# A change to a kernel

A Trainium2 kernel in raw Bass. Each change is traced through the code before it is run; then its result is given, and at the end why.

## The inputs

From the reference program:

~~~python
kernel_name = 'mk_adj_resnorm_d4_adj_r2_b1cbf4'
~~~

The reference program's inputs, by name, type and shape:

~~~text
x: float32 [8, 1024, 128]
adj: float32 [1024, 1024]
L0_gnn_W: float32 [128, 128]
L0_gnn_b_lin: float32 [128]
L0_gnn_b: float32 [128]
L1_gnn_W1: float32 [256, 128]
L1_gnn_b1: float32 [256]
L1_gnn_g1: float32 [256]
L1_gnn_be1: float32 [256]
L1_gnn_W2: float32 [128, 256]
L1_gnn_b2: float32 [128]
L1_gnn_g2: float32 [128]
L1_gnn_be2: float32 [128]
L2_gnn_W: float32 [3, 128, 128]
L2_gnn_bias: float32 [128]
L3_gnn_W: float32 [128, 128]
L3_gnn_a: float32 [256, 1]
~~~

## The kernel

This version passes the check below. Parts that the changes do not touch are left out, as marked.

~~~python
from contextlib import ExitStack
import concourse.bass as bass
from concourse import mybir
P = 128
EPS = 1e-5
DOWN = 2.0 ** -30
BIG = 1e30
NCONST = 7
CLAMP = 1e20
ARENA = 85
WS = P + 4
F32, F32R, BF16 = mybir.dt.float32, mybir.dt.float32r, mybir.dt.bfloat16
ALU, ACT = mybir.AluOpType, mybir.ActivationFunctionType
EQ = ALU.is_equal
class Batch:
    def __init__(self, b, n, p, count):
        self.b, self.n, self.p = b, n, p
        known = isinstance(b, int)
        self.prev = not known or b >= 1
        self.cur = not known or 0 <= b < count
        self.nxt = not known or b < count - 1
        self.index = b if known else None
def before(eng, count, body):
    body(Batch(-1, -1, 1, count))
def batches(eng, count, body):
    body(Batch(0, 0, 0, count))
    later_batches(eng, count, body)
def later_batches(eng, count, body):
    with eng.Fori(0, (count - 2) // 2) as i:
        body(Batch(i * 2 + 1, i, 1, count))
        body(Batch(i * 2 + 2, i + 1, 0, count))
    body(Batch(count - 1, (count - 1) // 2, 1, count))
def after(eng, count, body):
    body(Batch(count, count // 2, 0, count))
def for_batches(eng, count, body):
    before(eng, count, body)
    batches(eng, count, body)
    after(eng, count, body)
def graph_layers(nc, a, out):
    B, N, C = a["x"].shape
    NT = N // P
    HT = NT // 2
    HN = N // 2
    HB = a["w1t"].shape[1] // P
    assert C == P and NT == 8 and HB == 2 and B % 2 == 0
    with ExitStack() as ctx:
        def sb(name, shape, dt=F32):
            return ctx.enter_context(nc.sbuf_tensor(name, shape, dt))
        def sem(name):
            return ctx.enter_context(nc.semaphore(name))
        X = sb("X", [P, B, NT, C])
        AT = sb("AT", [P, NT, N], F32R)
        agHL = sb("agHL", [P, 2, N], F32R)
        G = sb("G", [P, NT, N], BF16)
# ... lines 55 to 84 left out
        with nc.sbuf_tensor("spare", [P, 4, N], F32) as spare:
            pass
        with nc.sbuf_tensor("FR", [P, 2, 2, N], F32R) as FR, nc.sbuf_tensor("arena", [P, ARENA * 256], F32) as arena:
            pass
        H = sb("H", [P, 4, NT, HN], F32R)
        sb("H_rest", [P, (ARENA - 48) * 256])
        def region(kb, size_kb):
            return arena[:, int(kb * 256):int((kb + size_kb) * 256)]
# ... lines 93 to 99 left out
        def attention_regions(xT_kb, hN_kb, width, T_kb, U_kb, PT_kb, PT_step, OT_kb, Y_kb):
            return (region(xT_kb, 4), region(hN_kb, width / 16).rearrange("p (q t c) -> p q t c", q=2, c=width),
                    region(T_kb, 16).rearrange("p (q n) -> p q n", q=4), region(U_kb, 8).rearrange("p (q n) -> p q n", q=2),
                    region(PT_kb, 2 * PT_step).rearrange("p (q n) -> p q n", q=2)[:, :, 0:NT * HN].rearrange(
                        "p q (m n) -> p q m n", m=NT),
                    region(OT_kb, 4).rearrange("p (q n) -> p q n", q=2),
                    region(Y_kb, 4).rearrange("p (q t c) -> p q t c", q=2, c=C))
        REG = {0: attention_regions(8, 12, C, 20, 36, 44, 16, 76, 80), 3: attention_regions(56, 60, WS, 68.25, 16, 0, 24, 40, 44)}
        scol = REG[3][1][:, :, :, C:WS]
        SJ = [dinvb[:], spare[:, 0]]
        U3 = [region(16, 4), region(20, 4), spare[:, 1], spare[:, 2]]
        xs = region(48, 8).rearrange("p (q t c) -> p q t c", q=2, c=C)
        Z1f = region(0, 84)
        DU = agHL[:, 0].rearrange("p (t n) -> p t n", t=NT)
# ... lines 114 to 121 left out
        def ps(name, shape):
            return ctx.enter_context(nc.psum_tensor(name, shape, F32))
        psS = [ps("psS0", [P, N]), ps("psS1", [P, N])]
# ... lines 125 to 142 left out
        dc_ok, a_ps, a_y, a_bn, a_mv, a_l, a_ln, a_step, a_nw, e_x, e_x4 = (
            sem(n) for n in "dc_ok a_ps a_y a_bn a_mv a_l a_ln a_step a_nw e_x e_x4".split())
        def att_semaphores(tag, own):
            names = ("zero_done w_done exp_done tr_done pt_done pv_done ot_done back_done bn_done lnexp_done newt_done "
                     "norm_done hn_ps hn_ok nm_ok rs_ok mv_ok l_ok newt_step y0_ok").split() + own.split()
            sems = {n: sem(f"{tag}_{n}") for n in names}
            sems["x_in"] = [sem(f"{tag}_x_in{i}") for i in range(2)]
            return sems
        A0 = att_semaphores("l0", "scores_done ht_ps hi_ok lo_ok")
        A3 = att_semaphores("l3", "leak_done xt_ps xt_ok u_ok sb_ps sj_ok res_ok norm_act norm_dve")
        A3["out_ok"] = [sem(f"l3_out_ok{i}") for i in range(2)]
        block = ctx.enter_context(nc.Block())
        def v4(t):
            return t.rearrange("p (t c) -> p t c", c=C)
        def xrow(b, t):
            return X2[:, bass.ds(b * N + t * C, C)]
        def zrow(h, b, c0, n):
            return Z1f[:, bass.ds(b * N + ((1 - h) * 48 * 256 + c0), n)]
        def slot(b):
            return region(48 + 4 * b, 4)
        def h_bank(t):
            return psS[t % 4 // 2][:, t % 2 * HN:(t % 2 + 1) * HN]
        def a_bank(i):
            return psS[1][:, i % 2 * HN:(i % 2 + 1) * HN]
        def last_norm(eng, op, q, r, sem_x):
            for t in {4: (0, 1), 5: (2, 3), 6: (4, 5), 7: (6, 7)}.get(r, ()):
                i = q * NT + t
                if t == 0:
                    eng.wait_ge(a_nw, 2)
                    alone(eng)
                n = op(X[:, 4 + q, t, :], rstdg[:, 1, i:i + 1], nbiasg[:, 1, i:i + 1])
                if t == NT - 1:
                    n.then_inc(sem_x, 1)
        def xall(b):
            return X2[:, bass.ds(b * N, N)]
        def parts(k):
            return FR[:, B % 2] if k.index == B else agHL
        def alone(eng):
            eng.sem_inc(gate, 1)
        BACK_AT, Y_AT, LN_EXP_AT, REFINE_AT, NORM_AT = (1, 5), (2, 6), (3, 6), (5, 7), (5, 7)
        def first_pe(pe):
            A = A0
            xT, hN, T, U, PT, OT, Y = REG[0]
            def scores(q, r, s):
                hi, lo = FR[:, q, 0], FR[:, q, 1]
                cs = slice(r * P, (r + 1) * P)
                for ch in range(2):
                    o = psS[r % 2][:, ch * HN:(ch + 1) * HN]
                    cc = slice(ch * HN, (ch + 1) * HN)
                    nc.tensor.matmul(o, hi[:, cs], hi[:, cc], start=True, stop=False)
                    nc.tensor.matmul(o, hi[:, cs], lo[:, cc], start=False, stop=False)
                    mm = nc.tensor.matmul(o, lo[:, cs], hi[:, cc], start=False, stop=True)
                mm.then_inc(A["scores_done"], 1)
            def body(k):
                b, p = k.b, k.p
                for r in range(NT):
# ... lines 199 to 259 left out
                    if r in (3, 4):
# ... lines 261 to 270 left out
                        nc.tensor.matmul(psB[:], w0[:], xtS[:, 1 - p, (r - 3) * HN:(r - 2) * HN],
                                         start=True, stop=True).then_inc(A["ht_ps"], 1)
                    if r in (6, 7):
                        pe.wait_ge(h32_ok, b * 2 + 4)
# ... lines 275 to 283 left out
        def first_act(act):
            A = A0
            xT, hN, T, U, PT, OT, Y = REG[0]
            def aux(b, p, r, cur):
                if r in (3, 4):
                    if cur is False and r == 3:
# ... lines 290 to 301 left out
            def ln_exp(b, r):
                h = LN_EXP_AT.index(r)
                half_no = b * 2 - 2 + h
                act.wait_ge(A["mv_ok"], half_no + 1)
                nc.scalar.activation(newt[:, h, 0, 0:HT], mv[:, h, 0:HT, 1], ACT.Ln,
                                     bias=epsc[:]).then_inc(A["l_ok"], 1)
                act.wait_ge(A["l_ok"], half_no + 1)
                nc.scalar.activation(newt[:, h, 1, 0:HT], newt[:, h, 0, 0:HT], ACT.Exp,
                                     scale=-0.5).then_inc(A["lnexp_done"], 1)
            def body(k):
                b, p = k.b, k.p
                for r in range(NT):
# ... lines 314 to 326 left out
                    if k.prev and r == 0 or k.cur and r >= 1:
# ... lines 328 to 331 left out
                        for half in range(2):
                            act.wait_ge(A["tr_done"], s * 2 - 1 + half)
                            nc.scalar.copy(PT[:, hq, half * HT:(half + 1) * HT, j * P:(j + 1) * P],
                                           v4(psT[half][:])).then_inc(A["pt_done"], 1)
                    if k.cur:
                        i = p * NT + r
                        act.wait_ge(A["nm_ok"], b * NT + r + 1)
# ... lines 339 to 342 left out
                    if k.prev and r in (0, 4):
                        h = 1 if r else 0
                        half_no = b * 2 - 2 + h
                        act.wait_ge(A["pv_done"], half_no + 1)
                        nc.scalar.copy(OT[:, h, :], psO[:]).then_inc(A["ot_done"], 1)
                    if k.prev and r in NORM_AT:
                        h = NORM_AT.index(r)
                        half_no = b * 2 - 2 + h
                        act.wait_ge(A["newt_done"], half_no + 1)
                        alone(act)
                        for t in range(HT):
                            n = nc.scalar.activation(xrow(b - 1, h * HT + t), Y[:, h, t, :], ACT.Identity,
# ... lines 355 to 365 left out
                    if k.index == -1 and r == NT - 1:
                        aux(b, p, NT - 1, False)
                    if k.index == B and r == 0:
                        act.wait_ge(dinv_ok, 1)
# ... lines 370 to 374 left out
        def first_dve(dve):
            A = A0
            xT, hN, T, U, PT, OT, Y = REG[0]
            def body(k):
                b, p = k.b, k.p
                for r in range(NT):
# ... lines 381 to 389 left out
                    if k.index == B and r == 1:
                        dve.wait_ge(db_ps, 1)
                        nc.vector.tensor_copy(dinvb[:], psS[0][:]).then_inc(dinvb_ok, 1)
                        scaled_lo(dve, 0, 0)
                    t_now = T[:, r % 4, :]
                    if k.cur:
                        if k.index == 0:
                            dve.wait_ge(g_cast, r + 1)
                        dve.wait_ge(A["scores_done"], s + 1)
                        nc.vector.scalar_tensor_tensor(U[:, r % 2, :], psS[r % 2][:], 0.0, G[:, r, :], EQ,
                                                       ALU.max).then_inc(A["zero_done"], 1)
                        if k.prev or r >= 4:
                            dve.wait_ge(A["tr_done"], s * 2 - 6)
                        dve.wait_ge(A["zero_done"], s + 1)
                        alone(dve)
                        nc.vector.tensor_tensor_reduce(t_now, psS[r % 2][:], U[:, r % 2, :], 1.0 / (DOWN * DOWN), -3e38,
                                                       ALU.subtract, ALU.max,
                                                       rowmax[:, i:i + 1]).then_inc(A["w_done"], 1)
                    if k.nxt and r in (4, 5):
                        cs = slice((r - 4) * HN, (r - 3) * HN)
                        dve.wait_ge(A["hi_ok"], b * 2 + r - 1)
# ... lines 411 to 430 left out
        def half_rows(dve, A, Y, b, h):
            alone(dve)
            for t in range(HT):
                y = nc.vector.scalar_tensor_tensor(Y[:, h, t, :], psB[:, t * P:(t + 1) * P],
                                                   rsum[:, h * HT + t:h * HT + t + 1], xrow(b, h * HT + t),
                                                   ALU.mult, ALU.add)
            y.then_inc(A["y0_ok"], 1)
            dve.wait_ge(A["y0_ok"], b * 2 + h + 1)
        def half_stats(dve, A, Y, half_no, h):
            for t in range(HT):
                nc.vector.bn_stats(stats[:, h, t, :], Y[:, h, t, :]).then_inc(A["bn_done"], 1)
            dve.wait_ge(A["bn_done"], half_no * HT + HT)
            alone(dve)
            for t in range(HT):
                m = nc.vector.bn_aggr(mv[:, h, t, :], stats[:, h, t, :])
            m.then_inc(A["mv_ok"], 1)
        def half_refine(dve, A, half_no, h):
            dve.wait_ge(A["lnexp_done"], half_no + 1)
            refine(dve, mv[:, h, 0:HT, 1], mv[:, h, 0:HT, 0], newt[:, h, :, 0:HT], rstd[:, h, 0:HT],
                   nbias[:, h, 0:HT], A["newt_step"], half_no, A["newt_done"])
        def pair_bank(index, i):
            if index == B and i == 3:
                return psS[0][:, 0:2 * P]
            return psO[:, i % 2 * 2 * P:(i % 2 + 1) * 2 * P]
        def last_pe(pe):
            A = A3
            xT, hN, T, U, PT, OT, Y = REG[3]
            def back(b, h):
                for t in range(HT):
                    tr = nc.tensor.transpose(psB[:, t * P:(t + 1) * P], OT[:, h, t * P:(t + 1) * P], ident[:])
                tr.then_inc(A["back_done"], 1)
            def values_and_scores(bank, tiles):
                for j, t in enumerate(tiles):
                    mm = nc.tensor.matmul(bank[:, j * WS:(j + 1) * WS], xT[:, t * P:(t + 1) * P], w3a[:],
                                          start=True, stop=True)
                mm.then_inc(A["hn_ps"], 1)
            def body(k, steps=range(NT)):
                b, p = k.b, k.p
                for r in steps:
                    s = b * NT + r
                    if k.prev and r == 0 or k.cur and r >= 1:
                        tile = (r - 1) % NT
                        pe.wait_ge(A["exp_done"], s)
                        for half in range(2):
                            if k.prev or r >= 2:
                                pe.wait_ge(A["pt_done"], s * 2 - 3 + half)
                            for m in range(HT):
# ... lines 478 to 481 left out
                    if k.prev and r == 3:
                        pe.wait_ge(A["ot_done"], b * 4)
                        if k.nxt:
                            pe.wait_ge(A["hn_ok"], b * 3 + 4)
                        else:
                            pe.wait_ge(A["y0_ok"], b * 2 - 1)
                        back(b - 1, 1)
                    if k.nxt and r == 2:
                        pe.wait_ge(A["xt_ok"], b * 2 + 4)
                        values_and_scores(psB, (6, 7))
                    if k.nxt and r in (3, 4):
                        if k.prev and r == 3:
                            pe.wait_ge(A["leak_done"], b * NT)
                        values_and_scores(psS[1 - p][:, (r - 3) * HN:(r - 2) * HN], range(3 * r - 9, 3 * r - 6))
                    if k.nxt and r == 5:
                        pe.wait_ge(A["hn_ok"], b * 3 + 6)
                        for t in range(NT):
                            tr = nc.tensor.transpose(psS[1 - p][:, t * P:(t + 1) * P],
                                                     scol[:, 1 - p, t, 2:3].broadcast_to([P, P]), ident[:])
                        tr.then_inc(A["sb_ps"], 1)
                    if k.cur and r == 7:
                        pe.wait_ge(A["ot_done"], b * 4 + 2)
                        if k.prev:
# ... lines 505 to 507 left out
                        back(b, 0)
                    if k.cur and r >= 3 or k.prev and r <= 2:
                        u = (r - 3) % NT
                        pair, part = u // 2, u % 2
                        bb, q = (b, p) if r >= 3 else (b - 1, 1 - p)
                        o = pair_bank(k.index, pair)
                        if part == 0:
                            pe.wait_ge(A["pt_done"], bb * 16 + 4 * pair + 4)
                            if k.index == B and pair == 3:
                                pe.wait_ge(A["leak_done"], (B - 1) * NT)
                            elif pair or k.prev:
                                pe.wait_ge(A["ot_done"], bb * 4 + pair)
                            if pair == 0:
# ... lines 521 to 525 left out
                        if part:
                            mm.then_inc(A["pv_done"], 1)
                    if k.nxt and r == 0:
                        pe.wait_ge(A["x_in"][1 - p], (k.n + (1 if p else 0)) * 16 + 16)
                        if k.prev:
                            pe.wait_ge(A["y0_ok"], b * 2 - 1)
                        elif k.cur:
                            pe.wait_ge(A["hn_ok"], b * 3 + 1)
                    if k.nxt and r == 1:
                        pe.wait_ge(A["xt_ok"], b * 2 + 3)
                    if k.nxt and r in (0, 1):
                        for t in range(HT):
                            tr = nc.tensor.transpose(psB[:, t * P:(t + 1) * P],
                                                     xs[:, 1 - p, r * HT + t, :], ident[:])
                        tr.then_inc(A["xt_ps"], 1)
            return body
        def last_act(act):
            A = A3
            xT, hN, T, U, PT, OT, Y = REG[3]
            def exponential(b, p, r):
                act.wait_ge(A["w_done"], b * NT + r + 1)
                alone(act)
                i = p * NT + r
                nc.scalar.activation(T[:, r % 4, :], T[:, r % 4, :], ACT.Exp, bias=negmax[:, i:i + 1], scale=-1.0,
                                     accum_out=sums[:, i:i + 1]).then_inc(A["exp_done"], 1)
            def rows(b, h):
                act.wait_ge(A["back_done"], b * 2 + 1 + h)
                act.wait_ge(A["rs_ok"], b * 2 + 1 + h)
                act.wait_ge(A["out_ok"][h], b * 16 + 16)
                alone(act)
                for t in range(HT):
                    y = nc.scalar.activation(Y[:, h, t, :], psB[:, t * P:(t + 1) * P], ACT.Copy,
                                             scale=rsum[:, h * HT + t:h * HT + t + 1])
                y.then_inc(A["y0_ok"], 1)
            def ln_exp(half_no, h):
                act.wait_ge(A["mv_ok"], half_no + 1)
                nc.scalar.activation(newt[:, h, 0, 0:HT], mv[:, h, 0:HT, 1], ACT.Ln,
                                     bias=epsc[:]).then_inc(A["l_ok"], 1)
                act.wait_ge(A["l_ok"], half_no + 1)
                nc.scalar.activation(newt[:, h, 1, 0:HT], newt[:, h, 0, 0:HT], ACT.Exp,
                                     scale=-0.5).then_inc(A["lnexp_done"], 1)
            def pair(b, i, index):
                act.wait_ge(A["pv_done"], b * 4 + i + 1)
                nc.scalar.copy(OT[:, i // 2, i % 2 * 2 * P:(i % 2 + 1) * 2 * P],
                               pair_bank(index, i)).then_inc(A["ot_done"], 1)
            def values(b, q, n, bank, t0, t1):
                act.wait_ge(A["hn_ps"], b * 3 + n)
                nc.scalar.copy(hN[:, q, t0:t1, :],
                               bank[:, 0:(t1 - t0) * WS].rearrange("p (t c) -> p t c", c=WS)).then_inc(A["hn_ok"], 1)
            def body(k, steps=range(NT), with_exp=True):
                b, p = k.b, k.p
                for r in steps:
                    s = b * NT + r
                    if k.cur and with_exp:
                        exponential(b, p, r)
                    if k.prev and r == 3 and k.index != B:
                        rows(b - 1, 1)
                    if k.cur and r == 7 and k.index != B - 1:
                        rows(b, 0)
                    if k.prev and r in (1, 5):
                        ln_exp(b * 2 - 2 + r // 5, r // 5)
                    if k.prev and r == 0 or k.cur and r >= 1:
                        t = (r - 1) % NT
                        if t % 2 == 0 and k.prev:
                            act.wait_ge(A["pv_done"], b * 4 - 3 + t // 2)
                        for half in range(2):
                            act.wait_ge(A["tr_done"], s * 2 - 1 + half)
                            nc.scalar.copy(PT[:, t // HT, half * HT:(half + 1) * HT, t % HT * P:(t % HT + 1) * P],
                                           v4(psT[half][:])).then_inc(A["pt_done"], 1)
                    if k.prev and r == 0:
                        pair(b - 1, 2, k.index)
                    if k.prev and r == 2:
                        pair(b - 1, 3, k.index)
                    if k.nxt and r in (0, 1):
                        act.wait_ge(A["xt_ps"], b * 2 + 3 + r)
                        nc.scalar.copy(xT[:, r * HN:(r + 1) * HN], psB[:]).then_inc(A["xt_ok"], 1)
                    if k.nxt and r == 2:
                        values(b, 1 - p, 4, psB, 6, 8)
                    if k.nxt and r in (3, 4):
                        values(b, 1 - p, r + 2, psS[1 - p][:, (r - 3) * HN:(r - 2) * HN], 3 * r - 9, 3 * r - 6)
                    if k.cur and r in (4, 6):
                        pair(b, r // 2 - 2, k.index)
                    if k.nxt and r == 6:
                        act.wait_ge(A["sb_ps"], b + 2)
                        if k.prev:
                            act.wait_ge(A["u_ok"], b * NT)
                        nc.scalar.copy(SJ[1 - p], psS[1 - p][:]).then_inc(A["sj_ok"], 1)
            return body, exponential
        def last_dve(dve):
            A = A3
            xT, hN, T, U, PT, OT, Y = REG[3]
            def body(k, steps=range(NT)):
                b, p = k.b, k.p
                for r in steps:
                    s = b * NT + r
                    if k.cur:
                        if k.prev or r >= 4:
                            dve.wait_ge(A["tr_done"], s * 2 - 6)
                        if r == 0:
                            dve.wait_ge(A["sj_ok"], b + 1)
                        dve.wait_ge(A["u_ok"], s + 1)
                        alone(dve)
                        nc.vector.scalar_tensor_tensor(T[:, r % 4, :], psS[p][:], scol[:, p, r, 0:1], U3[r % 4],
                                                       ALU.add, ALU.min).then_inc(A["leak_done"], 1)
                    if k.cur and r >= 1 or k.prev and r == 0:
                        q, rl = (p, r - 1) if r else (1 - p, NT - 1)
                        dve.wait_ge(A["leak_done"], s)
                        alone(dve)
                        nc.vector.tensor_tensor_reduce(T[:, rl % 4, :], T[:, rl % 4, :], G[:, rl, :], 1.0, CLAMP, ALU.add,
                                                       ALU.min, negmax[:, q * NT + rl:q * NT + rl + 1]).then_inc(
                                                           A["w_done"], 1)
                    if k.prev and r in (2, 6):
                        h = r // 6
                        dve.wait_ge(A["res_ok"], b * 2 - 1 + h)
                        half_stats(dve, A, Y, b * 2 - 2 + h, h)
                    if k.prev and r == 2:
                        dve.wait_ge(A["exp_done"], b * NT)
                        nc.vector.reciprocal(rsum[:, HT:NT],
                                             sums[:, (1 - p) * NT + HT:(2 - p) * NT]).then_inc(A["rs_ok"], 1)
                    if k.cur and r == 6:
                        dve.wait_ge(A["exp_done"], b * NT + HT)
                        nc.vector.reciprocal(rsum[:, 0:HT], sums[:, p * NT:p * NT + HT]).then_inc(A["rs_ok"], 1)
                    if k.prev and r in (3, 7):
                        half_refine(dve, A, b * 2 - 2 + r // 7, r // 7)
            return body
        def degrees(dve):
            for t in range(NT):
                nc.vector.tensor_tensor_reduce(diag_tmp[:, t, :], G[:, t, t * P:(t + 1) * P], ident[:], 1.0, 0.0,
                                               ALU.mult, ALU.add, deg[:, 2, t:t + 1]).then_inc(diag_ok, 1)
            dve.wait_ge(diag_ok, NT)
            nc.vector.tensor_scalar(dcol[:], deg[:, 2, :], -1.0, 1.0, ALU.mult, ALU.add).then_inc(dc_ok, 1)
            nc.vector.scalar_tensor_tensor(deg[:, 3, :], deg[:, 2, :], float(N), deg[:, 1, :], ALU.add,
                                           ALU.add).then_inc(dg_ok, 1)
            dve.wait_ge(dg_ok, 1)
            nc.vector.tensor_tensor(deg[:, 3, :], deg[:, 3, :], deg[:, 0, :], ALU.subtract).then_inc(dg_ok, 1)
        def scaled_hi(act, b, p):
            act.wait_ge(A0["norm_done"], b * 2 + 2)
            alone(act)
            for t in range(NT):
                h = nc.scalar.activation(FR[:, p, 0, t * P:(t + 1) * P], xrow(b, t), ACT.Copy, scale=dinv[:, t:t + 1])
            h.then_inc(ahi_ok, 1)
        def scaled_lo(dve, b, p):
            dve.wait_ge(ahi_ok, b + 1)
            alone(dve)
            for t in range(NT):
                lo = nc.vector.scalar_tensor_tensor(FR[:, p, 1, t * P:(t + 1) * P], xrow(b, t), dinv[:, t:t + 1],
                                                    FR[:, p, 0, t * P:(t + 1) * P].bitcast(F32), ALU.mult,
                                                    ALU.subtract)
            lo.then_inc(alo_ok, 1)
        def refine(dve, var, mean, tmp, y_out, nb_out, step, turn, done, eps=EPS):
            y0, q, f = tmp[:, 1], tmp[:, 2], tmp[:, 3]
            nc.vector.tensor_tensor(q, y0, y0, ALU.mult).then_inc(step, 1)
            dve.wait_ge(step, turn * 4 + 1)
            nc.vector.scalar_tensor_tensor(f, var, eps, q, ALU.add, ALU.mult).then_inc(step, 1)
            dve.wait_ge(step, turn * 4 + 2)
            nc.vector.tensor_scalar(q, f, -0.5, 1.5, ALU.mult, ALU.add).then_inc(step, 1)
            dve.wait_ge(step, turn * 4 + 3)
            nc.vector.tensor_tensor(y_out, y0, q, ALU.mult).then_inc(step, 1)
            dve.wait_ge(step, turn * 4 + 4)
            nc.vector.scalar_tensor_tensor(nb_out, mean, -1.0, y_out, ALU.mult, ALU.mult).then_inc(done, 1)
        @block.sync
        def _(sp):
# ... lines 688 to 704 left out
            def l0(k):
                if k.nxt and k.index not in (-1, 0):
                    sp.wait_ge(A0["ht_ps"], k.b * 2)
                    sp.dma_start(xtS[:, 1 - k.p], xtin[:, bass.ds((k.b + 1) * N, N)]).then_inc(
                        A0["x_in"][1 - k.p], 16)
                if k.cur:
                    if k.index == 0:
                        sp.wait_ge(at_cast, NT)
                    else:
                        sp.wait_ge(xr_in, k.b * 16)
                    sp.dma_start(v4(xall(k.b)), xin[:, bass.ds(k.b * NT, NT), :]).then_inc(xr_in, 16)
            for_batches(sp, B, l0)
            def l3_load(b, q):
                sp.dma_start(xs[:, q].rearrange("p t c -> p (t c)"), xall(b)).then_inc(A3["x_in"][q], 16)
            def l3(k, load):
                if load:
                    if k.index is None:
                        sp.wait_ge(e_x4, 4)
                    else:
                        sp.wait_ge(e_x, 3) if k.index == 0 else sp.wait_ge(e_x4, 4)
                    sp.wait_ge(A3["xt_ps"], k.b * 2 + 2)
                    alone(sp)
                    l3_load(k.b + 2, k.p)
                if k.prev:
                    for h in range(2):
                        sp.wait_ge(A3["norm_done"], k.b * 2 - 1 + h)
                        alone(sp)
                        sp.dma_start(outv[:, bass.ds((k.b - 1) * NT + h * HT, HT), :], REG[3][6][:, h]).then_inc(
                            A3["out_ok"][h], 16)
            for b in range(2):
                sp.wait_ge(e_x, b + 1)
                l3_load(b, b)
            l3(Batch(0, 0, 0, B), True)
            with sp.Fori(0, (B - 4) // 2) as i:
                l3(Batch(i * 2 + 1, i, 1, B), True)
                l3(Batch(i * 2 + 2, i + 1, 0, B), True)
            for b in range(B - 3, B):
                l3(Batch(b, b // 2, b % 2, B), b < B - 2)
# ... lines 743 to 750 left out
            for h in range(2):
                sp.wait_ge(A3["out_ok"][h], 16 * (B + 1))
        @block.gpsimd
        def _(pool):
            U = REG[0][3]
            nc.gpsimd.memset(U[:, 0, 0:P], 1.0).then_inc(setup_ok, 1)
            nc.gpsimd.memset(epsc[:], EPS).then_inc(setup_ok, 1)
            nc.gpsimd.memset(one[:], 1.0).then_inc(setup_ok, 1)
            pool.wait_ge(setup_ok, 1)
            nc.gpsimd.affine_select(out=ident[:], in_=U[:, 0, 0:P], compare_op=EQ, fill=0.0, base=0,
                                    pattern=[[-1, P]], channel_multiplier=1).then_inc(ident_ok, 1)
            pool.wait_ge(ident_ok, 1)
            def a_plus_i(t):
                pool.wait_ge(at_cast, t + 1)
                dblk = AT[:, t, t * P:(t + 1) * P]
                nc.gpsimd.tensor_tensor(dblk, dblk.bitcast(F32), ident[:], ALU.add).then_inc(tri_ok, 1)
            def l0(k):
                for r in range(NT):
                    i = k.p * NT + r
                    if k.index == 0 and r == 1:
                        pool.wait_ge(consts_in, 16 * NCONST)
                        nc.gpsimd.tensor_copy(w1HL[:, 0, :], w1t[:]).then_inc(w1_ok, 1)
                        pool.wait_ge(w1_ok, 1)
                        nc.gpsimd.tensor_tensor(w1HL[:, 1, :], w1t[:], w1HL[:, 0, :].bitcast(F32),
                                                ALU.subtract).then_inc(w1_ok, 1)
                    pool.wait_ge(A0["w_done"], k.b * NT + r + 1)
                    alone(pool)
                    nc.gpsimd.tensor_scalar(negmax[:, i:i + 1], rowmax[:, i:i + 1], -1.0, 0.0, ALU.mult,
                                            ALU.add).then_inc(A0["nm_ok"], 1)
                    if k.index == 0 and r >= 1:
                        a_plus_i(r - 1)
                    if r == NT - 1 and k.index == 0:
                        a_plus_i(r)
            batches(pool, B, l0)
            pool.wait_ge(ag_ps, 2 * B)
            pool.wait_ge(z_ps, 4 * B)
            for t in range(NT):
                blk = AT[:, t, t * P:(t + 1) * P]
                nc.gpsimd.affine_select(out=DU[:, t, :], in_=blk.bitcast(F32), compare_op=ALU.is_gt, fill=0.0, base=0,
                                        pattern=[[-1, P]], channel_multiplier=1).then_inc(dblk_ok, 1)
                pool.wait_ge(dblk_ok, t + 1)
                nc.gpsimd.affine_select(out=blk, in_=blk.bitcast(F32), compare_op=ALU.is_gt, fill=0.0, base=0,
                                        pattern=[[1, P]], channel_multiplier=-1).then_inc(lower_ok, 1)
            def zn(b):
                nc.gpsimd.tensor_scalar(slot(b), slot(b), bnsc[:, 2, 0:1], bnsc[:, 3, 0:1], ALU.mult,
                                        ALU.add).then_inc(zn_ok, 1)
            def x_bias(b):
                pool.wait_ge(t_ps, 2 * b + 2)
                nc.gpsimd.tensor_tensor(X[:, b], X[:, b], bias2[:].unsqueeze(1).broadcast_to([P, NT, C]),
                                        ALU.add).then_inc(xb_ok, 1)
            def x_diag(b):
                pool.wait_ge(h_r, NT * (b + 1))
                pool.wait_ge(xb_ok, b + 1)
                nc.gpsimd.tensor_tensor(X[:, b], X[:, b], v4(slot(b)), ALU.add).then_inc(rb_ok, 1)
            def norm_pool(x, scale, bias):
                return nc.gpsimd.tensor_scalar(x, x, scale, bias, ALU.mult, ALU.add)
            pool.wait_ge(bn2_ok, 2)
            pool.wait_ge(zn_ok, 1)
            zn(1)
            zn(2)
            for b in range(4):
                x_bias(b)
                zn(3 + b)
                x_diag(b)
            zn(7)
            for b in range(4, B):
                x_bias(b)
            pool.wait_ge(a_nw, 1)
            for b in range(4):
                alone(pool)
                for t in range(NT):
                    i = b * NT + t
                    n = norm_pool(X[:, b, t, :], rstdg[:, 0, i:i + 1], nbiasg[:, 0, i:i + 1])
                n.then_inc(e_x, 1)
                if b < 2:
                    x_diag(4 + 2 * b)
                    x_diag(5 + 2 * b)
            _, _, T, U, _, _, Y = REG[3]
            pool.wait_ge(a_ps, NT + 4)
            def l3(k):
                for r in range(NT):
                    s = k.b * NT + r
                    if k.prev and r in (2, 6):
                        h = r // 6
                        pool.wait_ge(A3["y0_ok"], k.b * 2 - 1 + h)
                        alone(pool)
                        y = Y[:, h].rearrange("p t c -> p (t c)")
                        nc.gpsimd.tensor_tensor(y, y, X2[:, bass.ds((k.b - 1) * N + h * HN, HN)],
                                                ALU.add).then_inc(A3["res_ok"], 1)
                    if k.cur:
                        if r == 0:
                            pool.wait_ge(A3["sj_ok"], k.b + 1)
                        if k.prev or r >= 4:
                            pool.wait_ge(A3["leak_done"], s - 3)
                        if k.index == 0 and r == 3:
                            pool.wait_ge(a_ps, NT + 6)
                        alone(pool)
                        nc.gpsimd.tensor_scalar(U3[r % 4], SJ[k.p], 0.2, scol[:, k.p, r, 1:2],
                                                ALU.mult, ALU.add).then_inc(A3["u_ok"], 1)
                    if k.index == 0:
                        last_norm(pool, norm_pool, 3, r, e_x4)
                    if k.prev and r in (3, 7):
                        half_norm(k.b * 2 - 2 + r // 7, r // 7)
            def half_norm(half_no, h):
                pool.wait_ge(A3["newt_done"], half_no + 1)
                alone(pool)
                for t in range(HT):
                    n = norm_pool(Y[:, h, t, :], rstd[:, h, t:t + 1], nbias[:, h, t:t + 1])
                n.then_inc(A3["norm_done"], 1)
            batches(pool, B, l3)
            half_norm(2 * B - 2, 0)
        @block.tensor
        def _(pe):
            pe.wait_ge(ident_ok, 1)
            for _ in range(12):
                nc.tensor.transpose(psO[:, 0:P], ident[:], ident[:])
            for_batches(pe, B, first_pe(pe))
            def keep_running(bank, count):
                for _ in range(count):
                    nc.tensor.matmul(bank, AT[:, 0, HN:HN + P], AT[:, 1, HN:N], start=True, stop=True)
            pe.wait_ge(consts_in, 16 * NCONST)
            zbanks = (psT[0], psT[1], psO, psB)
            def l1a(k):
                b, p = k.b, k.p
                if k.cur:
                    pe.wait_ge(alo_ok, b + 1)
                    if k.index == 0:
                        pe.wait_ge(tri_ok, NT)
                        pe.wait_ge(w1_ok, 2)
                    if k.prev:
                        pe.wait_ge(ag_ok, b * 2)
                    for q in range(2):
                        for m in range(NT):
                            for part in range(2):
                                mm = nc.tensor.matmul(psS[p][:, q * HN:(q + 1) * HN], FR[:, p, part, m * P:(m + 1) * P],
                                                      AT[:, m, q * HN:(q + 1) * HN], start=(m == 0 and part == 0),
                                                      stop=(m == NT - 1 and part == 1))
                        mm.then_inc(ag_ps, 1)
                if k.prev:
                    for i in range(4):
                        h, q = i % 2, i // 2
                        pe.wait_ge(z_ok, b * 4 - 3 + i)
                        pe.wait_ge(aglo_ok, b * 2 - 1 + q)
                        for wp, part in ((0, 0), (0, 1), (1, 0)):
                            mm = nc.tensor.matmul(zbanks[i][:], w1HL[:, wp, h * P:(h + 1) * P],
                                                  parts(k)[:, part, q * HN:(q + 1) * HN], start=(wp == part),
                                                  stop=(wp == 1))
                        mm.then_inc(z_ps, 1)
            for_batches(pe, B, l1a)
            pe.wait_ge(z_ok, 4 * B + 3)
            nc.tensor.matmul(psO[:, 0:2], w3t[:], acol[:], start=True, stop=True).then_inc(wa_ps, 1)
            keep_running(psS[1][:, 0:HN], 18)
            def l1b(k):
                if not k.cur:
                    return
                b, p = k.b, k.p
                if k.prev:
                    pe.wait_ge(z2_ok, b * 2)
                for q in range(2):
                    pe.wait_ge(relu_ok, b * 4 + q * 2 + 2)
                    for h in range(HB):
                        mm = nc.tensor.matmul(psS[p][:, q * HN:(q + 1) * HN], w2t[:, h, :],
                                              zrow(h, b, q * HN, HN), start=(h == 0), stop=(h == HB - 1))
                    mm.then_inc(z2_ps, 1)
            for_batches(pe, B, l1b)
            def c_tr(b):
                pe.wait_ge(zn_ok, b + 1)
                if b:
                    pe.wait_ge(c_y, 2 * b)
                for t in range(NT):
                    tr = nc.tensor.transpose((psO if t < HT else psB)[:, t % HT * P:(t % HT + 1) * P],
                                             slot(b)[:, t * P:(t + 1) * P], ident[:])
                tr.then_inc(c_ps, 1)
            def x_tr(b):
                for q in range(2):
                    pe.wait_ge(c_xa if q else c_x, b + 1)
                    if b:
                        pe.wait_ge(t_ok, 2 * b - 1 + q)
                    for t in range(HT):
                        tr = nc.tensor.transpose(psT[q][:, t * P:(t + 1) * P], X[:, b, q * HT + t, :], ident[:])
                    tr.then_inc(t_ps, 1)
            def h_mm(b):
                for t in range(NT):
                    i = b * NT + t
                    if t % HT == 0:
                        pe.wait_ge(t_ok, 2 * b + 1 + t // HT)
                    if i >= 4:
                        pe.wait_ge(h_lo, i - 3)
                    if b == 4 and t == 2:
                        pe.wait_ge(a_y, NT)
                    nc.tensor.matmul(h_bank(t)[:, 0:3 * C], slot(b)[:, t * P:(t + 1) * P], wl2f, start=True,
                                     stop=True).then_inc(h_ps, 1)
            def agg(g, nb):
                i = g * NT + nb
# ... lines 945 to 954 left out
                for j, (kind, m, a_blk) in enumerate(terms):
                    for part in range(2):
                        mm = nc.tensor.matmul(a_bank(i), a_blk, H[:, 2 * part + kind, m, :], start=(j + part == 0),
                                              stop=(j == len(terms) - 1 and part == 1))
                mm.then_inc(a_ps, 1)
            keep_running(psT[0][:], 14)
            c_tr(0)
            for b in range(4):
                c_tr(b + 1)
                if b == 0:
                    keep_running(psS[1][:, 0:HN], 16)
                x_tr(b)
                h_mm(b)
# ... lines 968 to 987 left out
        def _(act):
            act.preload_act_table_set("natural_log_exp_and_others")
            for_batches(act, B, first_act(act))
            def ln_exp(src, tmp, bias, l, l_value, done):
                nc.scalar.activation(tmp[:, 0], src, ACT.Ln, bias=bias).then_inc(l, 1)
                act.wait_ge(l, l_value)
                nc.scalar.activation(tmp[:, 1], tmp[:, 0], ACT.Exp, scale=-0.5).then_inc(done, 1)
            zbanks = (psT[0], psT[1], psO, psB)
            act.sem_inc(z_ok, 4)
            def l1a(k):
                b, p = k.b, k.p
                if k.prev:
                    for q in range(2):
                        act.wait_ge(ag_ok, b * 2 + 1 + q)
                        alone(act)
                        nc.scalar.copy(parts(k)[:, 0, q * HN:(q + 1) * HN],
                                       agS[:, 1 - p, q * HN:(q + 1) * HN]).then_inc(aghi_ok, 1)
                if k.nxt and k.index not in (-1, 0):
                    act.wait_ge(ag_ps, b * 2)
                    scaled_hi(act, b + 1, 1 - p)
                for bb in {B - 1: (), B: (B - 2, B - 1)}.get(k.index, (b - 1,) if k.prev else ()):
                    for i in range(4):
                        h, q = i % 2, i // 2
                        act.wait_ge(z_ps, bb * 4 + 1 + i)
                        alone(act)
                        nc.scalar.activation(zrow(h, bb, q * HN, HN), zbanks[i][:], ACT.Identity,
                                             bias=b1c[:, h:h + 1]).then_inc(z_ok, 1)
# ... lines 1015 to 1018 left out
            def l1b(k):
                b, p = k.b, k.p
                if k.nxt:
                    for i in range(2 * HB):
                        z = zrow(i % HB, b + 1, i // HB * HN, HN)
                        nc.scalar.activation(z, z, ACT.Relu, bias=bnsc[:, 1, i % HB:i % HB + 1],
                                             scale=bnsc[:, 0, i % HB:i % HB + 1]).then_inc(relu_ok, 1)
# ... lines 1026 to 1028 left out
            def c_lnexp(b):
                act.wait_ge(c_mv, b + 1)
                ln_exp(mv[:, 0, :, 1], newt[:, 0], epsc[:], c_l, b + 1, c_ln)
            def c_norm(b):
                act.wait_ge(c_nw, b + 1)
                alone(act)
                for t in range(HT, NT):
                    n = nc.scalar.activation(X[:, b, t, :], Yc[b % 2][:, t, :], ACT.Identity, bias=nbias[:, 0, t:t + 1],
                                             scale=rstd[:, 0, t:t + 1])
                n.then_inc(c_xa, 1)
            def x_t(b):
                for q in range(2):
                    act.wait_ge(t_ps, 2 * b + 1 + q)
                    nc.scalar.copy(slot(b)[:, q * HN:(q + 1) * HN], psT[q][:]).then_inc(t_ok, 1)
            def h_hi_diag(b, ts):
                for t in ts:
                    cs = slice(b % 4 * C, b % 4 * C + C)
                    act.wait_ge(h_ps, b * NT + t + 1)
                    nc.scalar.copy(H[:, 0:2, t, cs],
                                   h_bank(t)[:, C:3 * C].rearrange("p (k c) -> p k c", k=2)).then_inc(h_hi, 1)
                    nc.scalar.activation(slot(b)[:, t * P:(t + 1) * P], h_bank(t)[:, 0:C], ACT.Copy,
                                         scale=dcol[:, t:t + 1]).then_inc(h_r, 1)
            def g_lnexp(g):
                act.wait_ge(a_mv, NT * (g + 1))
                ln_exp(mvg[:, :, 1], newtg, epsc[:], a_l, g + 1, a_ln)
            def norm_act(x, scale, bias):
                return nc.scalar.activation(x, x, ACT.Identity, bias=bias, scale=scale)
# ... lines 1056 to 1085 left out
            act.wait_ge(A3["newt_done"], 2 * B)
            alone(act)
            for t in range(2):
                n = norm_act(REG[3][6][:, 1, t, :], rstd[:, 1, t:t + 1], nbias[:, 1, t:t + 1])
            n.then_inc(A3["norm_act"], 1)
        @block.vector
        def _(dve):
            dve.wait_ge(w0_in, 32)
            nc.vector.tensor_scalar(w0[:], w0[:], DOWN, None, ALU.mult).then_inc(w0_ok, 1)
            nc.vector.tensor_scalar(cols[:, 0:2], cols[:, 0:2], DOWN, None, ALU.mult).then_inc(w0_ok, 1)
            dve.wait_ge(w0_ok, 2)
            nc.vector.tensor_tensor(bsum, blin, b0c, ALU.add).then_inc(bsum_ok, 1)
            for_batches(dve, B, first_dve(dve))
            dve.sem_inc(ag_ok, 2)
            dve.sem_inc(z2_ok, 2)
            def l1a(k):
                b, p = k.b, k.p
                if k.prev:
                    for q in range(2):
                        cs = slice(q * HN, (q + 1) * HN)
                        dve.wait_ge(ag_ps, b * 2 - 1 + q)
                        nc.vector.tensor_tensor(agS[:, 1 - p, cs], psS[1 - p][:, cs], dinvb[:, cs],
                                                ALU.mult).then_inc(ag_ok, 1)
                    for q in range(2):
                        cs = slice(q * HN, (q + 1) * HN)
# ... lines 1111 to 1122 left out
            def bn_affine(n, gamma, beta, mv_done, ln_done, step, nw, ok, i):
# ... lines 1124 to 1130 left out
                dve.wait_ge(nw, 1)
                nc.vector.tensor_tensor(bnsc[:, i, 0:n], bnsc[:, 4, 0:n], gamma, ALU.mult).then_inc(ok, 1)
                nc.vector.tensor_tensor(bnsc[:, i + 1, 0:n], bnsc[:, 5, 0:n], gamma, ALU.mult).then_inc(nw, 1)
                dve.wait_ge(nw, 2)
                nc.vector.tensor_tensor(bnsc[:, i + 1, 0:n], bnsc[:, i + 1, 0:n], beta, ALU.add).then_inc(ok, 1)
            dve.wait_ge(zst_ok, 4 * B)
            bn_affine(HB, g1c, be1c, bn1_mv, bn1_ln, bn1_step, bn1_nw, bn1_ok, 0)
            def l1b(k):
                if not k.cur:
                    return
                g_row = G2[:, bass.ds(k.b * N, N)]
                nc.vector.tensor_scalar(g_row, g_row, BIG, None, ALU.mult).then_inc(g3_ok, 1)
                for q in range(2):
                    dve.wait_ge(z2_ps, k.b * 2 + 1 + q)
                    alone(dve)
                    nc.vector.tensor_scalar(zrow(0, k.b, q * HN, HN), psS[k.p][:, q * HN:(q + 1) * HN], b2c, None,
                                            ALU.add).then_inc(z2_ok, 1)
                for q in range(2):
                    dve.wait_ge(z2_ok, k.b * 2 + 3 + q)
# ... lines 1150 to 1152 left out
            for col, src, scale in ((0, 0, -1.0), (1, 0, -0.2), (2, 1, -1.0), (3, 1, -0.2)):
                nc.vector.tensor_scalar(wa[:, col:col + 1], psO[:, src:src + 1], scale, None,
                                        ALU.mult).then_inc(wa_ok, 1)
            for_batches(dve, B, l1b)
            dve.wait_ge(z2st_ok, 2 * B)
            bn_affine(1, g2c, be2c, bn2_mv, bn2_ln, bn2_step, bn2_nw, bn2_ok, 2)
            dve.wait_ge(bn2_ok, 2)
            def c_stats(b):
# ... lines 1161 to 1163 left out
                for h in range(2):
                    nc.vector.tensor_tensor(Yc[b % 2][:, h * HT:(h + 1) * HT, :], v4((psO, psB)[h][:]),
                                            X[:, b, h * HT:(h + 1) * HT, :], ALU.add).then_inc(c_y, 1)
                for t in range(NT):
                    dve.wait_ge(c_y, b * 2 + 1 + t // HT)
# ... lines 1169 to 1174 left out
            def c_norm(b):
                dve.wait_ge(c_ln, b + 1)
                if b:
                    dve.wait_ge(c_xa, b)
                refine(dve, mv[:, 0, :, 1], mv[:, 0, :, 0], newt[:, 0], rstd[:, 0, :], nbias[:, 0, :], c_step, b, c_nw)
                dve.wait_ge(c_nw, b + 1)
                alone(dve)
                for t in range(HT):
                    n = nc.vector.tensor_scalar(X[:, b, t, :], Yc[b % 2][:, t, :], rstd[:, 0, t:t + 1],
                                                nbias[:, 0, t:t + 1], ALU.mult, ALU.add)
                n.then_inc(c_x, 1)
            def h_low(b, ts):
                for t in ts:
                    cs = slice(b % 4 * C, b % 4 * C + C)
                    dve.wait_ge(h_hi, b * NT + t + 1)
                    dve.wait_ge(h_r, b * NT + t + 1)
                    nc.vector.tensor_tensor(H[:, 2:4, t, cs],
                                            h_bank(t)[:, C:3 * C].rearrange("p (k c) -> p k c", k=2),
                                            H[:, 0:2, t, cs].bitcast(F32), ALU.subtract).then_inc(h_lo, 1)
            def g_stats(g, nb):
                i = g * NT + nb
                if nb == 0:
                    dve.wait_ge(rb_ok, 4 * (g + 1))
                dve.wait_ge(a_ps, i + 1)
                y = X[:, 4 * g:4 * g + 4, nb, :]
                nc.vector.tensor_tensor(y, v4(a_bank(i)), y, ALU.add).then_inc(a_y, 1)
                dve.wait_ge(a_y, i + 1)
                alone(dve)
# ... lines 1203 to 1209 left out
            def g_refine(g):
                dve.wait_ge(a_mv, NT * (g + 1))
                dve.wait_ge(a_ln, g + 1)
                refine(dve, mvg[:, :, 1], mvg[:, :, 0], newtg, rstdg[:, g], nbiasg[:, g], a_step, g, a_nw)
            nc.vector.tensor_scalar(slot(0), slot(0), bnsc[:, 2, 0:1], bnsc[:, 3, 0:1], ALU.mult,
                                    ALU.add).then_inc(zn_ok, 1)
            c_stats(0)
            c_norm(0)
# ... lines 1218 to 1230 left out
            def norm_dve(x, scale, bias):
                return nc.vector.tensor_scalar(x, x, scale, bias, ALU.mult, ALU.add)
# ... lines 1233 to 1246 left out
            def l3_later(k):
                l3(k, range(2))
                if k.index is None:
                    dve.wait_ge(e_x4, 4)
                l3(k, range(2, NT))
            later_batches(dve, B, l3_later)
            l3(Batch(B, B // 2, 0, B), (0,))
            Y = REG[3][6]
# ... lines 1255 to 1269 left out
def kernel(x, adj, L0_gnn_W, L0_gnn_b_lin, L0_gnn_b, L1_gnn_W1, L1_gnn_b1, L1_gnn_g1, L1_gnn_be1, L1_gnn_W2,
# ... lines 1271 to 1274 left out
    def lay(v):
        return np.ascontiguousarray(np.asarray(v))
# ... lines 1277 to 1285 left out
    aps = {n: nc.dram_tensor(f"{n}_dram", v.shape, mybir.dt.from_np(v.dtype), kind="ExternalInput").ap()
           for n, v in arrays.items()}
    out = nc.dram_tensor("out_dram", x.shape, F32, kind="ExternalOutput").ap()
# ... lines 1289 to 1292 left out
~~~

## The check

Each version is built for the chip and then run in the instruction-level simulator with its race detector on. The run must end, and the outputs must be finite and agree with the reference within bounds. A version can fail by a data race, a semaphore race, a deadlock, NaN or inf, wrong values, a read of memory that it has not written, or a refusal by the build. The simulator fills memory that was never written with NaN and refuses most reads of bytes that still belong to an earlier tile.

## Change 1, to the kernel above

~~~diff
--- before.py
+++ after.py
@@ -578,6 +578,11 @@
                     s = b * NT + r
                     if k.cur and with_exp:
                         exponential(b, p, r)
+                    if k.nxt and r == 5:
+                        act.wait_ge(A["sb_ps"], b + 2)
+                        if k.prev:
+                            act.wait_ge(A["u_ok"], b * NT)
+                        nc.scalar.copy(SJ[1 - p], psS[1 - p][:]).then_inc(A["sj_ok"], 1)
                     if k.prev and r == 3 and k.index != B:
                         rows(b - 1, 1)
                     if k.cur and r == 7 and k.index != B - 1:
@@ -605,11 +610,6 @@
                         values(b, 1 - p, r + 2, psS[1 - p][:, (r - 3) * HN:(r - 2) * HN], 3 * r - 9, 3 * r - 6)
                     if k.cur and r in (4, 6):
                         pair(b, r // 2 - 2, k.index)
-                    if k.nxt and r == 6:
-                        act.wait_ge(A["sb_ps"], b + 2)
-                        if k.prev:
-                            act.wait_ge(A["u_ok"], b * NT)
-                        nc.scalar.copy(SJ[1 - p], psS[1 - p][:]).then_inc(A["sj_ok"], 1)
             return body, exponential
         def last_dve(dve):
             A = A3
@@ -829,7 +829,10 @@
             pool.wait_ge(a_ps, NT + 4)
             def l3(k):
                 for r in range(NT):
-                    s = k.b * NT + r
+                    if r < NT - 2:
+                        bound(k.b, k.p, r + 2, k.prev)
+                    elif k.nxt:
+                        bound(k.b + 1, 1 - k.p, r + 2 - NT, True)
                     if k.prev and r in (2, 6):
                         h = r // 6
                         pool.wait_ge(A3["y0_ok"], k.b * 2 - 1 + h)
@@ -837,26 +840,28 @@
                         y = Y[:, h].rearrange("p t c -> p (t c)")
                         nc.gpsimd.tensor_tensor(y, y, X2[:, bass.ds((k.b - 1) * N + h * HN, HN)],
                                                 ALU.add).then_inc(A3["res_ok"], 1)
-                    if k.cur:
-                        if r == 0:
-                            pool.wait_ge(A3["sj_ok"], k.b + 1)
-                        if k.prev or r >= 4:
-                            pool.wait_ge(A3["leak_done"], s - 3)
-                        if k.index == 0 and r == 3:
-                            pool.wait_ge(a_ps, NT + 6)
-                        alone(pool)
-                        nc.gpsimd.tensor_scalar(U3[r % 4], SJ[k.p], 0.2, scol[:, k.p, r, 1:2],
-                                                ALU.mult, ALU.add).then_inc(A3["u_ok"], 1)
                     if k.index == 0:
                         last_norm(pool, norm_pool, 3, r, e_x4)
                     if k.prev and r in (3, 7):
                         half_norm(k.b * 2 - 2 + r // 7, r // 7)
+            def bound(b, p, r, prev):
+                if r == 0:
+                    pool.wait_ge(A3["sj_ok"], b + 1)
+                if prev or r >= 4:
+                    pool.wait_ge(A3["leak_done"], b * NT + r - 3)
+                elif r == 3:
+                    pool.wait_ge(a_ps, NT + 6)
+                alone(pool)
+                nc.gpsimd.tensor_scalar(U3[r % 4], SJ[p], 0.2, scol[:, p, r, 1:2], ALU.mult,
+                                        ALU.add).then_inc(A3["u_ok"], 1)
             def half_norm(half_no, h):
                 pool.wait_ge(A3["newt_done"], half_no + 1)
                 alone(pool)
                 for t in range(HT):
                     n = norm_pool(Y[:, h, t, :], rstd[:, h, t:t + 1], nbias[:, h, t:t + 1])
                 n.then_inc(A3["norm_done"], 1)
+            for r in range(2):
+                bound(0, 0, r, False)
             batches(pool, B, l3)
             half_norm(2 * B - 2, 0)
         @block.tensor
~~~

### Trace

1. The hunks in order.
- `last_act`: the `SJ[1 - p]` copy (reads `psS[1-p]`, waits `sb_ps` and `u_ok`, increments `sj_ok`) moves from the end of step 6 to step 5, directly after `exponential`. It now precedes `ln_exp`, the `PT` copies and `pair` of that step.
- Pool `l3`: `s`, unused once the inline `U3` write is removed, goes. A call of `bound` for row r+2 is added at the head of each step, and rows 0 and 1 of the next batch are handled at steps 6 and 7 under `k.nxt`.
- Pool `l3`: the inline `U3` write, with its waits `sj_ok`, `leak_done` and `a_ps`, is removed.
- A new `bound(b, p, r, prev)` holds that write and those waits.
- Rows 0 and 1 of batch 0 are issued before `batches(pool, B, l3)`.

2. Is each row written exactly once and in order? The prologue gives (0,0) and (0,1). Batch 0 steps 0..5 give rows 2..7, and steps 6 and 7 give (1,0) and (1,1). A middle batch b gives rows 2..7, then (b+1, 0..1) with parity `1 - k.p`. Batch B-1 is `Batch(count - 1, ...)` with a known index, so `nxt` is false and only rows 2..7 run. The total is 8B increments of `u_ok` in row order. DVE's `u_ok >= s + 1` still names its own row.

3. Can `bound` overwrite a `U3` slot still being read? Row r reuses the slot of row r-4. `leak_done >= b*NT + r - 3` covers that leak. For (1,0) the wait is 8-3 = 5, which is leak 4 of batch 0, the reader of slot 0. For (1,3) it is 8, leak 7. For batch 0 rows 0..3 no leak exists, and `prev` is passed as False there: as a literal for rows 0 and 1 in the prologue, and for rows 2 and 3 because `Batch(0,...)` has `prev` false. For (1,0) and (1,1) it is passed as True. The slots are safe.

4. The removed block held `a_ps >= NT + 6` for batch 0 row 3, whose slot `spare[:, 2]` shares bytes with `H`. The `elif r == 3` branch keeps it. It applies only without `prev` and below row 4, so only batch 0 reaches it. Rows 0, 1 and 2 come before it in program order, as before, and still follow `a_ps >= NT + 4`. The terms of `agg` are left out, but the wait for each slot is the same as before.

5. Who writes the early operands? `bound(b+1, ..., 0)` reads `SJ[1-p]` and `scol[:, 1-p, ...]`. It waits `sj_ok >= b + 2`. That increment follows the copy, which follows `sb_ps >= b + 2`, and PE issued those transposes after `hn_ok >= b*3 + 6`, all three value copies. Row 1 follows on the same queue. Both operands are complete.

6. Does the moved copy destroy an `SJ` still in use, or read `psS[1-p]` early? The old reader is batch b-1, whose eighth `u_ok` is required by `u_ok >= b * NT`. Pool reaches it at step 5 of batch b-1. PE's transposes finish before `sb_ps`, and batch b-1's leaks left that bank before PE's step 3 (`leak_done >= b * NT`). No printed PE step writes `psS[1-p]` between steps 5 and 7, so no bank pair is opened.

7. Can ACT hang at step 5 waiting for `sb_ps`? PE's step 5 first transposes under `exp_done >= b*8+5` (row 4) and `pt_done >= s*2-3+half` (copies of ACT step 4). Then it needs `hn_ok >= b*3+6`, from ACT step 4. PE's step 5 product, which waits `pt_done >= bb*16 + 8`, is coded after the `sb_ps` transposes. Step 3 and 4 products need `pt_done >= bb*16 + 4`, from ACT steps 1 and 2, and under `k.prev` `ot_done >= bb*4`, from ACT step 2. PE therefore gets there without ACT's later step 5 work.

8. `exponential` for row 5 needs `w_done` of row 5, which DVE issues at its step 6 after leak 6. Leak 6 needs `u_ok >= b*8+7`, now from Pool step 4, which waits `leak_done >= b*8+3` only. DVE's leak 6 and row-5 minimum come before its step 6 `res_ok` wait. That closes without Pool step 6.

9. Is there a ring through Pool step 6? Pool waits there for `sj_ok >= b+2` before the residual add of half 1. DVE `half_stats` waits for that add, and ACT's `ln_exp` at step 5 waits for `mv_ok` from that `half_stats`. With the copy at its old place after `ln_exp`, the ring would close. The new place puts the copy ahead of `ln_exp(b * 2 - 2 + r // 5, r // 5)`, so `sj_ok` does not depend on `mv_ok` of that half. The ring is open.

10. The other half: Pool step 2 now waits `leak_done >= b*8+1` (leak 0) before the add of half 0. DVE's step 0 needs `sj_ok`, `u_ok` and `tr_done >= b*16-6`, all earlier. Step 3 waits leak 1, before DVE's step 2 `res_ok` wait. Step 4 waits leak 2, also before it. Step 5 waits leak 3, after that wait, but the add was issued at Pool step 2. Pool's step 3 `half_norm` needs DVE step 3, whose leak needs row 3, issued at Pool step 1. Step 7's `half_norm` needs DVE step 7, whose row 7 came at Pool step 5. No cycle.

11. Batch 0: `last_norm` for slot 3 ends at step 7 with `e_x4`, now behind the wait for `sj_ok >= 2`. Does that value need `e_x4`? Batch 1's load waits `e_x` only (`sp.wait_ge(e_x, b + 1)`), and batch 0's extra load waits `e_x, 3`. DVE waits `e_x4` only in batch 1 between steps 1 and 2, after leak 5 of batch 0, which (1,1) needs. This holds.

12. Step -1 of ACT: `nxt` is true and `prev` false, so the copy waits `sb_ps >= 1` and gives `sj_ok` 1 for the prologue. The calls of `body` with their `steps` lie in left-out lines of the ACT block, so whether any call selects steps oddly cannot be checked. Nothing printed shows that.

13. Operands: `bound` uses the same Pool `tensor_scalar` on SBUF operands. The Trainium skill bars GpSimd from PSUM, and none is used. ACT still reads PSUM and writes SBUF. Each engine remains the only incrementer of `u_ok` and `sj_ok`, so the counts stay unambiguous.

14. Weighing: the riskiest new access is Pool's early read of the next batch's `SJ` and `scol`, closed by `pool.wait_ge(A["sj_ok"]...)` in its `A3` form. The riskiest new wait is that same line ahead of the residual add, closed by the copy standing before `ln_exp`. The residue of doubt is the left-out calls of `body`. The forecast is that the version passes.

Verdict before the run: it passes the check (chance of passing: 85 in 100).

### Result

The version passed the check.

## Why change 1 passed

A near version deadlocked:

~~~text
DeadlockException: Deadlock detected!
simulate(): machine quiescent with 19 timeline(s) still parked — deadlock:
  core 0 I-183: parked on SemWait { wait: SyncWait { sync_type: semaphore, id: 226, ant_name: Some("l3_norm_done"), wait_mode: sem_ge_reg, wait_value: None, wait_reg: Some("SP_tmp_156") }, receive_overhead_ns: 0 }
  core 0 I-3207: parked on SemWait { wait: SyncWait { sync_type: semaphore, id: 219, ant_name: Some("l3_pt_done"), wait_mode: sem_ge_reg, wait_value: None, wait_reg: Some("PE_tmp_3204") }, receive_overhead_ns: 29 }
[cut]
~~~

From that version to this one:

~~~diff
--- before.py
+++ after.py
@@ -579,4 +579,9 @@
                     if k.cur and with_exp:
                         exponential(b, p, r)
+                    if k.nxt and r == 5:
+                        act.wait_ge(A["sb_ps"], b + 2)
+                        if k.prev:
+                            act.wait_ge(A["u_ok"], b * NT)
+                        nc.scalar.copy(SJ[1 - p], psS[1 - p][:]).then_inc(A["sj_ok"], 1)
                     if k.prev and r == 3 and k.index != B:
                         rows(b - 1, 1)
@@ -606,9 +611,4 @@
                     if k.cur and r in (4, 6):
                         pair(b, r // 2 - 2, k.index)
-                    if k.nxt and r == 5:
-                        act.wait_ge(A["sb_ps"], b + 2)
-                        if k.prev:
-                            act.wait_ge(A["u_ok"], b * NT)
-                        nc.scalar.copy(SJ[1 - p], psS[1 - p][:]).then_inc(A["sj_ok"], 1)
             return body, exponential
         def last_dve(dve):
~~~

The most fragile place is Pool's step 6. `bound(k.b + 1, 1 - k.p, r + 2 - NT, True)` waits `sj_ok >= b + 2` there, ahead of the residual add that raises `res_ok` to 2b. DVE's `half_stats` at step 6 waits for that add. ACT's `ln_exp(b * 2 - 2 + r // 5, r // 5)` at step 5 waits for the `mv_ok` it produces, also 2b.

What keeps it right is `nc.scalar.copy(SJ[1 - p], psS[1 - p][:])` standing before `ln_exp`. Its own needs, `sb_ps >= b + 2` and `u_ok >= b * NT`, come from earlier work.

The near version differs only in holding the same block after `ln_exp`, the `PT` copies and `pair`. The ring closes: ACT waits `mv_ok`, DVE waits `res_ok`, Pool waits `sj_ok`, and that increment stands behind ACT's wait. It first closes at batch 1, since batch 0 has no `k.prev`.

The message names victims: I-3207 on `l3_pt_done`, likely PE waiting for `PT` copies stuck behind `ln_exp`, and I-183 on `l3_norm_done`, likely SP's output loop. The ring's own three waits are not in the part printed. The deciding rule comes from the code: each engine's program order together with these semaphore waits.

On a chip. No chip run of this version is shown, and a pass in the simulator leaves that open.

The trace in hindsight. The forecast was right. Step 9 decided it: it names the ring through Pool step 6 and the copy's new place ahead of `ln_exp`, which is exactly the near version's difference.

Step 11 is false in "DVE waits `e_x4` only in batch 1 between steps 1 and 2". `l3_later` waits whenever `k.index is None`, which is every batch in the loop, 1 to B-2. Its closure still holds, as batch 1 meets that wait first and it comes after leak 5 of batch 0. Step 1 is also false in "`pair` of that step": `pair` runs only at steps 0, 2, 4 and 6, so at step 5 the copy precedes only `ln_exp` and the `PT` copies, which changes nothing in the argument.

Steps 4, 11 and 12 touch left-out lines: the terms of `agg`, DVE's batch-0 calls and ACT's calls of `body`. The pass settles those doubts for the simulator only.

To carry over. When a producer's wait is moved ahead of other work on its queue, follow that other work through every engine back to the awaited increment, and check that the incrementing instruction stands before any wait on that work in its own queue.
